# A change to a kernel

A Trainium2 kernel in raw Bass. Each change is traced through the code before it is run; then its result is given, and at the end why.

## The kernel

This version passes the check below. Parts that the changes do not touch are left out, as marked.

~~~python
import concourse.bass as bass
from concourse import mybir
from contextlib import ExitStack
import numpy as np
FP32 = mybir.dt.float32
BF16 = mybir.dt.bfloat16
F32R = mybir.dt.float32r
ALU = mybir.AluOpType
ACT = mybir.ActivationFunctionType
AX = mybir.AxisListType
D = 128
SEQS = 8
L = 512
TOK = SEQS * L
CH = 512
# ... lines 16 to 31 left out
HT = 3
HW = [128, 128, HID - 256]
MLP = 512
MT = MLP // 128
def layernorm_stage(nc, ps, sem, tag, src, dst, ones, eps, src2=None):
    with ExitStack() as c:
# ... lines 38 to 41 left out
        centered = sem(f"centered_{tag}")
        squared = sem(f"squared_{tag}")
# ... lines 44 to 46 left out
        with nc.Block() as block:
            @block.tensor
            def _(pe):
                with pe.Fori(0, SEQS) as i:
                    if src2 is not None:
                        pe.wait_ge(summed, i + 1)
                    nc.tensor.matmul(ps[:, bass.ds(i * CH, CH)], ones[:, :], src(i),
                                     start=True, stop=True).then_inc(mean_done, 1)
                with pe.Fori(0, SEQS) as i:
                    pe.wait_ge(squared, i + 1)
                    nc.tensor.matmul(ps[:, bass.ds(i * CH, CH)], ones[:, :], sq[:, bass.ds(i * CH, CH)],
                                     start=True, stop=True).then_inc(var_done, 1)
            @block.vector
            def _(dve):
                if src2 is not None:
                    with dve.Fori(0, SEQS) as i:
                        nc.vector.tensor_tensor(src(i), src(i), src2(i), ALU.add).then_inc(summed, 1)
                with dve.Fori(0, SEQS) as i:
                    dve.wait_ge(mean_done, i + 1)
                    nc.vector.tensor_tensor(dst(i), src(i), ps[:, bass.ds(i * CH, CH)],
                                            ALU.subtract).then_inc(centered, 1)
                with dve.Fori(0, SEQS) as i:
                    dve.wait_ge(std_done, i + 1)
                    nc.vector.reciprocal(sd[:, bass.ds(i * CH, CH)],
                                         sd[:, bass.ds(i * CH, CH)]).then_inc(rstd_done, 1)
                with dve.Fori(0, SEQS) as i:
                    dve.wait_ge(rstd_done, i + 1)
                    nc.vector.tensor_tensor(dst(i), dst(i), sd[:, bass.ds(i * CH, CH)], ALU.mult)
            @block.scalar
            def _(act):
                with act.Fori(0, SEQS) as i:
                    act.wait_ge(centered, i + 1)
                    nc.scalar.activation(sq[:, bass.ds(i * CH, CH)], dst(i), ACT.Square).then_inc(squared, 1)
                with act.Fori(0, SEQS) as i:
# ... lines 81 to 87 stand in the diff
        HALF = 64
        CHUNKS = L // HALF
        VSTEP = 128 + DK
        PASSES = 4
        TOTAL = SEQS * PASSES
# ... lines 93 to 108 left out
        q = sb("q", [128, 2, L])
        qd = sb("qd", [128, 2, L])
        kz = sb("kz", [128, 2, 4, L])
        kv = sb("kv", [128, 2, TPS, 256])
        ksq = sb("ksq", [128, TPS, 128])
        krs = sb("krs", [128, TPS, HEADS])
        kg = sb("kg", [128, TPS, HEADS])
# ... lines 116 to 126 stand in the diff
        gamma_ready = sem("ret_gamma_ready")
        ln_ready = sem("ret_ln_ready")
        power_done = sem("ret_power_done")
        tables_ready = sem("ret_tables_ready")
        w_ready = sem("ret_w_ready")
        vz_zeroed = sem("ret_vz_zeroed")
        item_done = sem("ret_item_done")
# ... lines 134 to 148 left out
        state_done = sem("ret_state_done")
        held_ready = sem("ret_held_ready")
        y_read = sem("ret_y_read")
        out_read = sem("ret_out_read")
        added = sem("ret_added")
# ... lines 154 to 172 stand in the diff
        def bank(*item):
            return PG[use[item] % 2]
        def emptied(pe, *item):
            n = use[item] - 2
            if n < 0:
                return
            what, b, k = order[n]
            if what == "kv":
                pe.wait_ge(kv_read, 2 * b + k + 1)
            elif what == "q":
                pe.wait_ge(q_read, b + 1)
# ... lines 184 to 190 stand in the diff
            b, p = divmod(u, PASSES)
            return b, p // 2, p % 2
# ... lines 193 to 204 stand in the diff
                    pool.wait_ge(q_read, b + 1)
                    if b >= 2:
                        pool.wait_ge(crossed, b - 1)
                    nc.gpsimd.tensor_tensor(qd[:, b % 2, :].rearrange("p (c t) -> p c t", t=HALF),
                                            q[:, b % 2, :].rearrange("p (c t) -> p c t", t=HALF),
                                            qdec[:, :].unsqueeze(1).broadcast_to([128, CHUNKS, HALF]),
                                            ALU.mult).then_inc(qd_ready, 1)
                def decayed_k(b):
                    pool.wait_ge(kg_ready, b + 1)
                    if b:
                        pool.wait_ge(item_done, use[("state", b - 1, 1)] + 1)
                    nc.gpsimd.tensor_tensor(kd[:, :, :].rearrange("p t (h d) -> p t h d", d=DK),
                                            kv[:, b % 2, :, 0:128].rearrange("p t (h d) -> p t h d", d=DK),
                                            kg[:, :, :].unsqueeze(3).broadcast_to([128, TPS, HEADS, DK]),
                                            ALU.mult).then_inc(kd_ready, 1)
                def diagonal(b):
                    pool.wait_ge(state_done, (CHUNKS - 1) * (b + 1))
                    if b >= 2:
                        pool.wait_ge(crossed, b - 1)
# ... lines 224 to 244 stand in the diff
                    b, tp, rp = place(u)
                    pe.wait_ge(k_read, b + 1)
                    if u >= 2:
# ... lines 248 to 259 left out
                def weigh(u):
                    b, tp, rp = place(u)
                    pe.wait_ge(at_ready, 2 * u + 2)
                    if u % PASSES == 0:
# ... lines 264 to 278 left out
                def across(b):
                    pe.wait_ge(held_ready, b + 1)
                    pe.wait_ge(qd_ready, b + 1)
                    for n in range(1, CHUNKS):
                        last = nc.tensor.matmul(PY[n % 2][:, n // 2 * HALF:(n // 2 + 1) * HALF],
# ... lines 284 to 291 stand in the diff
                                                wkv[:, :], start=True, stop=True)
                    last.then_inc(item_done, 1)
                def columns(what, b):
                    emptied(pe, what, b, 0)
                    nc.tensor.matmul(bank(what, b, 0), wq[:, :] if what == "q" else wkv[:, 0:128], xn(b),
                                     start=True, stop=True).then_inc(item_done, 1)
                def states(b):
                    emptied(pe, "state", b, 0)
                    emptied(pe, "state", b, 1)
                    pe.wait_ge(kd_ready, b + 1)
                    for n in range(CHUNKS - 1):
                        f, t = n % 2, n // 2
                        r = slice(f * HALF, (f + 1) * HALF)
                        last = nc.tensor.matmul(bank("state", b, f)[:, t * 128:(t + 1) * 128], kd[r, t, :],
                                                kv[r, b % 2, t, 128:256], start=True, stop=True)
                    last.then_inc(item_done, 2)
                def output(b):
                    emptied(pe, "out", b, 0)
# ... lines 310 to 336 stand in the diff
                steps = [0]
                def link(ins):
                    steps[0] += 1
                    ins.then_inc(prep, 1)
                    dve.wait_ge(prep, steps[0])
                def decayed(u):
# ... lines 343 to 346 left out
                    for rr in range(2):
                        nc.vector.tensor_tensor(at[:, u % 3, rr, :].rearrange("p (t a) -> p t a", t=2),
                                                PS[2 * rp + rr].rearrange("p (t a) -> p t a", t=2),
                                                decay[:, 2 * rp + rr, :, :].rearrange("p i t -> p (i t)").unsqueeze(
                                                    1).broadcast_to([128, 2, 4 * HALF]), ALU.mult).then_inc(at_ready, 1)
                def sum_squares(b):
                    dve.wait_ge(ksq_done, b + 1)
                    nc.vector.tensor_reduce(krs[:, :, :], ksq[:, :, :].rearrange("p t (h d) -> p t h d", d=DK),
                                            AX.X, ALU.add).then_inc(ksum_done, 1)
                def inverse(b):
# ... lines 357 to 361 left out
                    nc.vector.tensor_tensor(kg[:, :, :], krs[:, :, :],
                                            kdec[:, :].unsqueeze(1).broadcast_to([128, TPS, HEADS]),
                                            ALU.mult).then_inc(kg_ready, 1)
                def values(b):
                    if b >= 2:
                        dve.wait_ge(weighed, PASSES * (b - 1))
                    for t in range(TPS):
                        out = vz[:, b % 2, t, :].rearrange("p (i a) -> p i a", a=VSTEP)[:, :, 0:128]
                        v = kv[:, b % 2, t, 128:256].rearrange("p (r i d) -> p i r d", r=4, d=DK)
                        s = krs[:, t, :].rearrange("p (r i) -> p i r", r=4)
                        last = nc.vector.tensor_tensor(out.rearrange("p i (r a) -> p i r a", r=4)[:, :, :, 0:DK], v,
                                                       s.unsqueeze(3).broadcast_to([128, 4, 4, DK]), ALU.mult)
# ... lines 374 to 382 stand in the diff
                        else:
# ... lines 384 to 389 stand in the diff
                wk3 = wkv[:, 0:128].rearrange("p (h d) -> p h d", d=DK)
                link(nc.vector.tensor_reduce(small[:, :], wk3, AX.X, ALU.add))
# ... lines 392 to 397 stand in the diff
                nc.vector.tensor_scalar(gam[:, :], gam[:, :], 2.0 ** -64, None, ALU.max).then_inc(gamma_ready, 1)
                nc.vector.memset(vz[:, :, :, :], 0.0).then_inc(vz_zeroed, 1)
                dve.wait_ge(power_done, 1)
                nc.vector.tensor_tensor(decay[:, :, :, :].rearrange("p r i t -> p (r i) t"),
                                        decay[:, :, :, :].rearrange("p r i t -> p (r i) t"),
                                        seen[:, :].unsqueeze(1).broadcast_to([128, HEADS, HALF]),
# ... lines 404 to 420 stand in the diff
                def copy_rows(b, k):
                    act.wait_ge(item_done, use[("kv", b, k)] + 1)
                    if b >= 2 and k == 0:
                        act.wait_ge(vz_ready, b - 1)
                        act.wait_ge(item_done, use[("state", b - 2, 1)] + 1)
                    nc.scalar.activation(kv[:, b % 2, 2 * k:2 * k + 2, :].rearrange("p t a -> p (t a)"),
                                         bank("kv", b, k), ACT.Copy).then_inc(kv_read, 1)
                def square(b):
                    act.wait_ge(kv_read, 2 * b + 2)
                    if b:
                        act.wait_ge(ksum_done, b)
                    nc.scalar.activation(ksq[:, :, :], kv[:, b % 2, :, 0:128], ACT.Square).then_inc(ksq_done, 1)
                def deviation(b):
# ... lines 434 to 439 stand in the diff
                        act.wait_ge(scores_done, PASSES * (b - 1))
                        act.wait_ge(qd_ready, b - 1)
                    nc.scalar.activation(q[:, b % 2, :], bank("q", b, 0), ACT.Copy).then_inc(q_read, 1)
                def copy_k(b):
                    act.wait_ge(item_done, use[("k", b, 0)] + 1)
                    if b >= 2:
                        act.wait_ge(scores_done, PASSES * (b - 1))
                    for i in range(4):
                        last = nc.scalar.activation(kz[:, b % 2, i, :], bank("k", b, 0), ACT.Copy,
                                                    scale=pick[:, i:i + 1])
                    last.then_inc(k_read, 1)
                def copy_y(b):
                    act.wait_ge(crossed, b + 1)
                    if b:
                        act.wait_ge(item_done, use[("out", b - 1, 0)] + 1)
                    both = ps[:, 4 * CH:6 * CH].rearrange("p (f a) -> p f a", f=2)[:, :, 0:TPS * HALF]
                    for f in range(2):
                        last = nc.scalar.activation(y[:, :, f, :],
                                                    both[:, f, :].rearrange("p (n t) -> p n t", t=HALF), ACT.Copy)
                    last.then_inc(y_read, 1)
                def copy_out(b):
                    act.wait_ge(item_done, use[("out", b, 0)] + 1)
                    if b:
                        act.wait_ge(added, b)
                    nc.scalar.activation(po[:, :], bank("out", b, 0), ACT.Copy).then_inc(out_read, 1)
                act.wait_ge(neg_ready, 1)
                nc.scalar.activation(gam[:, :], gam[:, :], ACT.Exp).then_inc(exp_ready, 1)
                act.wait_ge(gamma_ready, 1)
                nc.scalar.activation(lng[:, :], gam[:, :], ACT.Ln).then_inc(ln_ready, 1)
                act.wait_ge(ln_ready, 1)
                for h in range(HEADS):
                    nc.scalar.activation(decay[:, h // 4, h % 4, :], lag[:, :], ACT.Exp, scale=lng[:, h:h + 1])
# ... lines 472 to 493 stand in the diff
        def sb(name, shape, dt=FP32):
            return c.enter_context(nc.sbuf_tensor(f"sm_{name}", shape, dt))
        LEAD = 8
        STEPS = QUADS * TPS
        TOTAL = SEQS * STEPS
# ... lines 499 to 506 left out
        for u in range(-21, TOTAL + 24):
# ... lines 508 to 518 left out
        rope = sb("rope", [128, 4, L])
        raw = sb("raw", [128, 4, L])
        hi = sb("hi", [128, 2, L], F32R)
        lo = sb("lo", [128, 2, L], F32R)
        qs = sb("qs", [128, 2, QUADS, L], F32R)
        ks = sb("ks", [128, 2, QUADS, L], F32R)
# ... lines 525 to 527 left out
        pt = sb("pt", [128, RING, 4, L])
        yt = sb("yt", [128, 2, L])
        rden = sb("rden", [128, 2, TPS, 4])
        yn = sb("yn", [128, TPS, HEADS, DK])
        yd = sb("yd", [128, L])
        loaded = sem("sm_loaded")
# ... lines 534 to 536 left out
        item_done = sem("sm_item_done")
# ... lines 538 to 562 left out
        order = [items[u] for u in sorted(items)]
        def emptied(engine, n):
            what, b, k = order[n]
            if what == "rows":
                engine.wait_ge(raw_ready, 4 * b + k + 1)
            elif what == "values":
                engine.wait_ge(v_ready, b + 1)
            elif what == "maxima":
                engine.wait_ge(mt_ready, b * QUADS + k + 1)
            elif what == "across":
                engine.wait_ge(yn_ready, b * QUADS + k + 1)
            elif what == "back":
                engine.wait_ge(yd_ready, b + 1)
            else:
                engine.wait_ge(out_read, b + 1)
# ... lines 578 to 580 left out
        with nc.Block() as block:
            @block.sync
            def _(sp):
                for dst, name in ((wp[:, :, :], "sm_wp"), (bp[:, :], "sm_bp"), (rope[:, :, :], "c_rope"),
                                  (wv[:, :], "sm_wv"), (wo[:, :], "sm_wo"), (bo[:, :], "sm_bo")):
                    sp.dma_start(dst, w[name]).then_inc(loaded, 16)
                sp.dma_start(bv[:, :], w["sm_bv"].partition_broadcast(128)).then_inc(loaded, 16)
# ... lines 588 to 622 left out
            def _(pool):
                nc.gpsimd.memset(ks[:, :, :, :].bitcast(FP32), 0.0).then_inc(zeroed, 1)
                nc.gpsimd.memset(unit, 1.0).then_inc(zeroed, 1)
                pool.wait_ge(loaded, 112)
                for b in range(SEQS):
                    for t in range(2):
                        for s in range(2):
                            kind = 2 * t + s
                            pool.wait_ge(raw_ready, 4 * b + kind + 1)
                            nc.gpsimd.tensor_tensor(raw[:, kind, :], raw[:, kind, :], rope[:, kind, :],
                                                    ALU.mult).then_inc(turned, 1)
                        pool.wait_ge(turned, 4 * b + 2 * t + 2)
                        nc.gpsimd.tensor_tensor(raw[:, 2 * t, :], raw[:, 2 * t, :], raw[:, 2 * t + 1, :],
                                                ALU.add).then_inc(rot_ready, 1)
                        pool.wait_ge(hi_ready, 2 * b + t + 1)
                        if b:
                            pool.wait_ge(rows_loaded[t], 12 * 16 * b)
                        nc.gpsimd.tensor_tensor(lo[:, t, :], raw[:, 2 * t, :], hi[:, t, :].bitcast(FP32),
                                                ALU.subtract).then_inc(lo_ready, 1)
            @block.tensor
            def _(pe):
# ... lines 644 to 721 left out
            def _(dve):
# ... lines 723 to 773 left out
            def _(act):
# ... lines 775 to 829 left out
def transformer_stage(nc, ps, sem, w, xa, ones, eps, ident):
    with ExitStack() as c:
        def sb(name, shape, dt=FP32):
            return c.enter_context(nc.sbuf_tensor(f"tr_{name}", shape, dt))
# ... lines 834 to 872 left out
        on = sb("on", [128, 2, CH])
# ... lines 874 to 876 left out
        xsq = sb("xsq", [128, L])
        rst = sb("rst", [128, L])
        cor = sb("cor", [128, L])
# ... lines 880 to 921 left out
        centered = sem("tr_centered")
        squared = sem("tr_squared")
        lnv_done = sem("tr_lnv_done")
        rst_ready = sem("tr_rst_ready")
        var_read = sem("tr_var_read")
        refined = sem("tr_refined")
        normed = sem("tr_normed")
# ... lines 929 to 947 left out
        turns, use = [], {}
# ... lines 949 to 973 left out
        def emptied(pe, turn):
# ... lines 975 to 999 left out
        def bank(turn):
            return PT[use[turn] % 2]
# ... lines 1002 to 1006 left out
        with nc.Block() as block:
            @block.sync
            def _(sp):
# ... lines 1010 to 1088 left out
            def _(pool):
# ... lines 1090 to 1100 left out
                def scale(n, i):
# ... lines 1102 to 1106 left out
                def add(n, i):
# ... lines 1108 to 1154 left out
            def _(pe):
# ... lines 1156 to 1243 left out
                        last = nc.tensor.transpose(bank(("on", n, f))[:, i * 128:(i + 1) * 128],
                                                   on[:, f, i * 128:(i + 1) * 128], ident[:, :])
# ... lines 1246 to 1262 left out
                def mean(j):
                    emptied(pe, ("mean", j))
                    pe.wait_ge(xf_loaded, 32 * (j + 1))
                    nc.tensor.matmul(bank(("mean", j)), ones[:, :], xf[:, :], start=True, stop=True).then_inc(turn_done, 1)
                def variance(j):
                    emptied(pe, ("var", j))
                    pe.wait_ge(squared, j + 1)
                    nc.tensor.matmul(bank(("var", j)), ones[:, :], xsq[:, :], start=True, stop=True).then_inc(turn_done, 1)
# ... lines 1271 to 1332 left out
            def _(dve):
# ... lines 1334 to 1382 left out
                def normalize(n, f):
                    dve.wait_ge(pv_done, n + 1)
                    dve.wait_ge(rr_ready, n + 1)
                    if f == 0 and n:
                        dve.wait_ge(turn_done, use[("on", n - 1, 1)] + 1)
                    r = rr[:, :, :].rearrange("p e (i f) -> p e i f", f=2)[:, :, :, f]
                    nc.vector.tensor_tensor(on[:, f, :].rearrange("p (e i d) -> p e i d", e=2, d=DH),
                                            PV[f].rearrange("p (e i d) -> p e i d", e=2, d=DH),
                                            r.unsqueeze(3).broadcast_to([128, 2, 4, DH]),
                                            ALU.mult).then_inc(on_ready, 1)
                def residual(h):
                    dve.wait_ge(turn_done, use[("wo", h)] + 1)
                    cols = slice(h % (2 * SEQS) * 2 * TILE, (h % (2 * SEQS) + 1) * 2 * TILE)
                    nc.vector.tensor_tensor(xa[:, cols], xa[:, cols], bank(("wo", h))[:, 0:2 * TILE],
                                            ALU.add).then_inc(xb_ready, 1)
                def center(j):
                    dve.wait_ge(turn_done, use[("mean", j)] + 1)
                    if j:
                        dve.wait_ge(turn_done, use[("val", j - 1, HT - 1)] + 1)
                    nc.vector.tensor_tensor(xc[:, :], xf[:, :], bank(("mean", j)), ALU.subtract).then_inc(centered, 1)
                def correction(j):
                    dve.wait_ge(rst_ready, j + 1)
                    if j:
                        dve.wait_ge(normed, j)
                    nc.vector.scalar_tensor_tensor(cor[:, :], bank(("var", j)), eps[:, 0:1], rst[:, :], ALU.add,
                                                   ALU.mult).then_inc(var_read, 1)
# ... lines 1409 to 1456 left out
            def _(act):
# ... lines 1458 to 1501 left out
                def inverse_norms(n):
# ... lines 1503 to 1506 left out
                    nc.scalar.activation(rn[:, n % 2, :, :].rearrange("p a h -> p (a h)"), ln[:, :], ACT.Exp,
                                         scale=-0.5).then_inc(rn_ready, 1)
# ... lines 1509 to 1522 left out
                def square_x(j):
                    act.wait_ge(centered, j + 1)
                    nc.scalar.activation(xsq[:, :], xc[:, :], ACT.Square).then_inc(squared, 1)
                def inverse_deviation(j):
                    act.wait_ge(turn_done, use[("var", j)] + 1)
                    if j:
                        act.wait_ge(normed, j)
                    nc.scalar.activation(rst[:, :], bank(("var", j)), ACT.Ln, bias=eps[:, 0:1]).then_inc(lnv_done, 1)
                    act.wait_ge(lnv_done, j + 1)
                    nc.scalar.activation(rst[:, :], rst[:, :], ACT.Exp, scale=-0.5).then_inc(rst_ready, 1)
                def affine(j):
# ... lines 1534 to 1536 left out
                    nc.scalar.activation(xc[:, :], xc[:, :], ACT.Identity, bias=lnb[:, 0:1],
                                         scale=lng[:, 0:1]).then_inc(xn_ready, 1)
                def gelu(j, i):
# ... lines 1540 to 1542 left out
                    nc.scalar.activation(hb[0:HW[i], i, :], bank(("gate", j, i))[0:HW[i], :], ACT.Gelu,
                                         bias=b1[0:HW[i], HT + i:HT + i + 1]).then_inc(gelu_done, 1)
# ... lines 1545 to 1597 left out
def mlp_stage(nc, ps, sem, w, xn, xr, xcat, ones4, eps):
    with ExitStack() as c:
        def sb(name, shape, dt=FP32):
            return c.enter_context(nc.sbuf_tensor(f"ml_{name}", shape, dt))
# ... lines 1602 to 1616 left out
        rst = sb("rst", [128, CH])
        cor = sb("cor", [128, 2, CH])
        res = sb("res", [128, CH])
        loaded = sem("ml_loaded")
# ... lines 1621 to 1632 left out
        centered = sem("ml_centered")
        squared = sem("ml_squared")
# ... lines 1635 to 1637 left out
        rst_ready = sem("ml_rst_ready")
# ... lines 1639 to 1643 left out
        stored = sem("ml_stored")
        PERIODS = SEQS + 3
        def bank(k):
            return ps[:, k * CH:(k + 1) * CH]
        def is_seq(i):
            return 0 <= i < SEQS
        with nc.Block() as block:
            @block.sync
            def _(sp):
                sp.dma_start(wf[:, :], w["ml_wf"]).then_inc(loaded, 16)
                sp.dma_start(wp[:, :, :], w["ml_wp"]).then_inc(loaded, 16)
                sp.dma_start(lnw[:, :], w["ml_lnw"]).then_inc(loaded, 16)
                sp.dma_start(lnb[:, :], w["ml_lnb"]).then_inc(loaded, 16)
                for i in range(SEQS):
                    sp.wait_ge(out_ready, i + 1)
                    sp.dma_start(xcat[:, i * CH:(i + 1) * CH], xr(i)).then_inc(stored, 16)
                sp.wait_ge(stored, 16 * SEQS)
            @block.gpsimd
            def _(pool):
# ... lines 1663 to 1691 left out
            def _(pe):
# ... lines 1693 to 1700 left out
                def mean(i):
                    pe.wait_ge(gsum_done, i + 1)
                    if i:
                        pe.wait_ge(centered, MT * i)
                    for k in range(2):
                        last = nc.tensor.matmul(bank(4), ones4[:, :], gs[:, i % 2, k, :], start=(k == 0), stop=(k == 1))
                    last.then_inc(mean_done, 1)
                def variance(i):
                    pe.wait_ge(ssum_done, i + 1)
                    if i:
                        pe.wait_ge(cor_ready, i)
                    for k in range(2):
                        last = nc.tensor.matmul(bank(5), ones4[:, :], ss[:, k, :], start=(k == 0), stop=(k == 1))
                    last.then_inc(var_done, 1)
                def output(i):
                    pe.wait_ge(centered, MT * (i + 1))
# ... lines 1717 to 1741 left out
            def _(dve):
# ... lines 1743 to 1747 left out
                def center(i):
                    dve.wait_ge(mean_done, i + 1)
                    for j in range(MT):
                        h = g[:, i % 3, j, :]
                        nc.vector.tensor_tensor(h, h, bank(4), ALU.subtract).then_inc(centered, 1)
                def sum_squares(i):
                    dve.wait_ge(squared, i + 1)
                    if i:
                        dve.wait_ge(var_done, i)
                    nc.vector.tensor_tensor(ss[:, :, :], sq[:, 0:2, :], sq[:, 2:4, :], ALU.add).then_inc(ssum_done, 1)
                def correction(i):
                    dve.wait_ge(rst_ready, i + 1)
                    if i >= 2:
                        dve.wait_ge(scaled_out, i - 1)
                    nc.vector.scalar_tensor_tensor(cor[:, i % 2, :], bank(5), eps[:, 0:1], rst[:, :], ALU.add,
                                                   ALU.mult).then_inc(cor_ready, 1)
                def final(i):
# ... lines 1765 to 1768 left out
                    nc.vector.tensor_tensor(res[:, :], bank(6 + i % 2), cor[:, i % 2, :], ALU.mult).then_inc(scaled_out, 1)
                    dve.wait_ge(scaled_out, i + 1)
                    nc.vector.scalar_tensor_tensor(xr(i), res[:, :], shift[:, 0:1], xr(i), ALU.add,
                                                   ALU.add).then_inc(out_ready, 1)
                dve.wait_ge(loaded, 64)
# ... lines 1774 to 1782 left out
                nc.vector.tensor_tensor(wt[:, :], wf[:, :], neg[:, :], ALU.subtract).then_inc(cut_ready, 1)
# ... lines 1784 to 1787 left out
                nc.vector.tensor_tensor(m, m, neg[:, :], ALU.subtract).then_inc(cut_ready, 1)
                dve.wait_ge(shift_done, 1)
                link(nc.vector.tensor_copy(shift[:, :], bank(4)[:, 0:1]))
                nc.vector.tensor_tensor(wp[:, :, :], wp[:, :, :], lnw[:, :].unsqueeze(2).broadcast_to([128, MT, 128]),
                                        ALU.mult).then_inc(scaled, 1)
# ... lines 1793 to 1801 left out
            @block.scalar
            def _(act):
                def high(i):
                    if i >= 2:
                        act.wait_ge(fc_done, MT * (i - 1))
                    nc.scalar.activation(xhi[:, i % 2, :], xn(i), ACT.Copy).then_inc(hi_ready, 1)
# ... lines 1808 to 1813 left out
                def square(i):
                    act.wait_ge(centered, MT * (i + 1))
                    if i:
                        act.wait_ge(ssum_done, i)
                    nc.scalar.activation(sq[:, :, :].rearrange("p j t -> p (j t)"),
                                         g[:, i % 3, :, :].rearrange("p j t -> p (j t)"),
                                         ACT.Square).then_inc(squared, 1)
                def inverse(i):
# ... lines 1822 to 1824 left out
                    nc.scalar.activation(rst[:, :], bank(5), ACT.Ln, bias=eps[:, 0:1]).then_inc(ln_done, 1)
                    act.wait_ge(ln_done, i + 1)
                    nc.scalar.activation(rst[:, :], rst[:, :], ACT.Exp, scale=-0.5).then_inc(rst_ready, 1)
                high(0)
                for t in range(PERIODS):
                    if is_seq(t + 1):
                        high(t + 1)
                    if is_seq(t):
                        gelu(t)
                    if is_seq(t - 1):
                        square(t - 1)
                    if is_seq(t - 2):
                        nc.scalar.preload_act_table_set("natural_log_exp_and_others")
                        inverse(t - 2)
def program(nc, w, out):
    ctx = ExitStack()
    with ctx:
        def sem(name):
            return ctx.enter_context(nc.semaphore(name))
        def sb(name, shape, dt=FP32):
            return ctx.enter_context(nc.sbuf_tensor(name, shape, dt))
        xa = sb("xa", [128, TOK])
        ones = sb("ones", [128, 128])
        ones4 = sb("ones4", [128, 128])
        eps = sb("eps", [128, 1])
# ... lines 1850 to 1880 stand in the diff
            with nc.Block() as block:
                @block.sync
                def _(sp):
                    sp.dma_start(xr[:, :], kept).then_inc(x_back, 16)
                    sp.wait_ge(x_back, 16)
            layernorm_stage(nc, ps, sem, "b", plain(xr), plain(xa), ones, eps, src2=plain(xa))
            softmax_stage(nc, ps, sem, w, plain(xa), plain(xr), ident)
            mlp_stage(nc, ps, sem, w, plain(xa), plain(xr), out, ones4, eps)
def constants():
# ... lines 1890 to 1899 left out
    t["c_ident"] = np.eye(128, dtype=f)
# ... lines 1901 to 1914 left out
    pos = np.arange(L, dtype=f)
# ... lines 1916 to 1918 left out
    power = (pos - L // 2) / f(WIN // 2)
# ... lines 1920 to 1994 left out
~~~

## The check

Each version is built for the chip and then run in the instruction-level simulator with its race detector on. The run must end, and the outputs must be finite and agree with the reference within bounds. A version can fail by a data race, a semaphore race, a deadlock, NaN or inf, wrong values, a read of memory that it has not written, or a refusal by the build. The simulator fills memory that was never written with NaN and refuses most reads of bytes that still belong to an earlier tile.

## Change 1, to the kernel above

~~~diff
--- before.py
+++ after.py
@@ -81,7 +81,7 @@
                     act.wait_ge(var_done, i + 1)
                     nc.scalar.activation(sd[:, bass.ds(i * CH, CH)], ps[:, bass.ds(i * CH, CH)], ACT.Sqrt,
                                          bias=eps[:, 0:1]).then_inc(std_done, 1)
-def retention_stage(nc, ps, sem, w, xn, xr, eps):
+def retention_stage(nc, ps, sem, w, xn, xr, kept, ones, eps, ident):
     with ExitStack() as c:
         def sb(name, shape, dt=FP32):
             return c.enter_context(nc.sbuf_tensor(f"ret_{name}", shape, dt))
@@ -116,11 +116,25 @@
         kd = sb("kd", [128, TPS, 128])
         vz = sb("vz", [128, 2, TPS, 4 * VSTEP])
         at = sb("at", [128, 3, 2, CH])
+        gain = sb("gain", [128, 2, CH])
         state = sb("state", [128, CHUNKS - 1, 128])
         held = sb("held", [128, 2, CHUNKS - 1, 128])
         y = sb("y", [128, TPS, 2, HALF])
         po = sb("po", [128, L])
+        xsq = sb("xsq", [128, L])
+        rst = sb("rst", [128, L])
+        cor = sb("cor", [128, L])
         loaded = sem("ret_loaded")
+        x_loaded = sem("ret_x_loaded")
+        centered = sem("ret_centered")
+        squared = sem("ret_squared")
+        lnv_done = sem("ret_lnv_done")
+        rst_ready = sem("ret_rst_ready")
+        var_read = sem("ret_var_read")
+        refined = sem("ret_refined")
+        normed = sem("ret_normed")
+        gain_read = sem("ret_gain_read")
+        stored = sem("ret_stored")
         prep = sem("ret_prep")
         neg_ready = sem("ret_neg_ready")
         exp_ready = sem("ret_exp_ready")
@@ -154,19 +168,25 @@
         PS = [ps[:, j * CH:(j + 1) * CH] for j in range(4)]
         PY = [ps[:, (4 + f) * CH:(5 + f) * CH] for f in range(2)]
         PG = [ps[:, (6 + g) * CH:(7 + g) * CH] for g in range(2)]
-        LOADS = 16 * 11
+        LOADS = 16 * 12
+        def is_seq(b):
+            return 0 <= b < SEQS
         order, use = [], {}
-        for u in range(-PASSES, TOTAL + 2):
+        for u in range(-2 * PASSES, TOTAL + 2):
             b, p = divmod(u, PASSES)
-            if p == 0 and b + 1 < SEQS:
+            if p == 0 and is_seq(b + 1):
                 order += [("kv", b + 1, 0), ("kv", b + 1, 1)]
-            if p == 1 and b + 1 < SEQS:
+            if p == 0 and is_seq(b + 2):
+                order.append(("mean", b + 2, 0))
+            if p == 1 and is_seq(b + 1):
                 order.append(("q", b + 1, 0))
-            if p == 1 and b >= 1:
+            if p == 1 and is_seq(b - 1):
                 order.append(("out", b - 1, 0))
-            if p == 2 and b + 1 < SEQS:
+            if p == 1 and is_seq(b + 2):
+                order.append(("var", b + 2, 0))
+            if p == 2 and is_seq(b + 1):
                 order.append(("k", b + 1, 0))
-            if p == 3 and b + 1 < SEQS:
+            if p == 3 and is_seq(b + 1):
                 order += [("state", b + 1, 0), ("state", b + 1, 1)]
         for n, item in enumerate(order):
             use[item] = n
@@ -184,7 +204,11 @@
             elif what == "k":
                 pe.wait_ge(k_read, b + 1)
             elif what == "state":
-                pe.wait_ge(state_done, (CHUNKS - 1) * (b + 1) - k)
+                pe.wait_ge(gain_read, 2 * b + k + 1)
+            elif what == "mean":
+                pe.wait_ge(centered, b + 1)
+            elif what == "var":
+                pe.wait_ge(var_read, b + 1)
             else:
                 pe.wait_ge(out_read, b + 1)
         def place(u):
@@ -193,12 +217,22 @@
         with nc.Block() as block:
             @block.sync
             def _(sp):
+                def load_x(b):
+                    sp.dma_start(xr(b), w["x"][:, b * L:(b + 1) * L]).then_inc(x_loaded, 16)
+                load_x(0)
                 for dst, name in ((gam[:, HEADS:HEADS + 1], "ret_lgp"), (lag[:, :], "c_lag"), (left[:, :], "c_left"),
                                   (ahead[:, :], "c_ahead"), (wq[:, :], "ret_wq"), (wkv[:, :], "ret_wkv"),
                                   (seen[:, :], "c_seen"), (pick[:, :], "c_quad"), (blocks[:, :], "c_blocks"),
                                   (wo[:, :], "ret_wo")):
                     sp.dma_start(dst, w[name]).then_inc(loaded, 16)
                 sp.dma_start(gam[:, 0:HEADS], w["log_gamma"].partition_broadcast(128)).then_inc(loaded, 16)
+                sp.dma_start(ident[:, :], w["c_ident"]).then_inc(loaded, 16)
+                for b in range(1, SEQS):
+                    load_x(b)
+                for b in range(SEQS):
+                    sp.wait_ge(added, b + 1)
+                    sp.dma_start(kept[:, b * L:(b + 1) * L], xr(b)).then_inc(stored, 16)
+                sp.wait_ge(stored, 16 * SEQS)
             @block.gpsimd
             def _(pool):
                 def decayed_q(b):
@@ -224,21 +258,32 @@
                     nc.gpsimd.tensor_tensor(held[:, b % 2, :, :], state[:, :, :],
                                             blocks[:, :].unsqueeze(1).broadcast_to([128, CHUNKS - 1, 128]),
                                             ALU.mult).then_inc(held_ready, 1)
+                def normalize(b):
+                    pool.wait_ge(var_read, b + 1)
+                    nc.gpsimd.tensor_tensor(cor[:, :], cor[:, :], rst[:, :], ALU.mult).then_inc(refined, 1)
+                    pool.wait_ge(refined, 3 * b + 1)
+                    nc.gpsimd.tensor_scalar(cor[:, :], cor[:, :], -0.5, 1.5, ALU.mult, ALU.add).then_inc(refined, 1)
+                    pool.wait_ge(refined, 3 * b + 2)
+                    nc.gpsimd.tensor_tensor(cor[:, :], cor[:, :], rst[:, :], ALU.mult).then_inc(refined, 1)
+                    pool.wait_ge(refined, 3 * b + 3)
+                    nc.gpsimd.tensor_tensor(xn(b), xn(b), cor[:, :], ALU.mult).then_inc(normed, 1)
                 def residual(b):
                     pool.wait_ge(out_read, b + 1)
                     nc.gpsimd.tensor_tensor(xr(b), xr(b), po[:, :], ALU.add).then_inc(added, 1)
-                pool.wait_ge(tables_ready, 1)
-                for u in range(-PASSES, TOTAL + 2):
+                for u in range(-2 * PASSES, TOTAL + 3):
                     b, p = divmod(u, PASSES)
-                    if p == 1 and b + 1 < SEQS:
+                    if u == -PASSES:
+                        pool.wait_ge(tables_ready, 1)
+                    if p == 1 and is_seq(b + 1):
                         decayed_q(b + 1)
-                    if p == 1 and 0 <= b < SEQS:
+                    if p == 1 and is_seq(b):
                         diagonal(b)
-                    if p == 2 and b + 1 < SEQS:
+                    if p == 2 and is_seq(b + 1):
                         decayed_k(b + 1)
-                    if p == 2 and 0 <= b - 1 < SEQS:
+                    if p == 2 and is_seq(b + 2):
+                        normalize(b + 2)
+                    if p == 2 and is_seq(b - 1):
                         residual(b - 1)
-                residual(SEQS - 1)
             @block.tensor
             def _(pe):
                 def score(u):
@@ -284,8 +329,19 @@
                                                 held[:, b % 2, n - 1, :], qd[:, b % 2, n * HALF:(n + 1) * HALF],
                                                 start=False, stop=True, skip_group_check=True)
                     last.then_inc(crossed, 1)
+                def mean(b):
+                    emptied(pe, "mean", b, 0)
+                    pe.wait_ge(x_loaded, 16 * (b + 1))
+                    nc.tensor.matmul(bank("mean", b, 0), ones[:, :], xr(b), start=True, stop=True).then_inc(item_done, 1)
+                def variance(b):
+                    emptied(pe, "var", b, 0)
+                    pe.wait_ge(squared, b + 1)
+                    nc.tensor.matmul(bank("var", b, 0), ones[:, :], xsq[:, :], start=True,
+                                     stop=True).then_inc(item_done, 1)
                 def rows(b, k):
                     emptied(pe, "kv", b, k)
+                    if k == 0:
+                        pe.wait_ge(normed, b + 1)
                     for t in range(2):
                         t0 = (2 * k + t) * TILE
                         last = nc.tensor.matmul(bank("kv", b, k)[:, t * 256:(t + 1) * 256], xn(b)[:, t0:t0 + TILE],
@@ -310,27 +366,32 @@
                     pe.wait_ge(y_read, b + 1)
                     nc.tensor.matmul(bank("out", b, 0), wo[:, :], y[:, :, :, :].rearrange("p n f t -> p (n f t)"),
                                      start=True, stop=True).then_inc(item_done, 1)
-                pe.wait_ge(loaded, LOADS)
-                pe.wait_ge(w_ready, 1)
-                for u in range(-PASSES, TOTAL + 2):
+                for u in range(-2 * PASSES, TOTAL + 2):
                     b, p = divmod(u, PASSES)
+                    if u == -PASSES:
+                        pe.wait_ge(loaded, LOADS)
+                        pe.wait_ge(w_ready, 1)
                     if 0 <= u < TOTAL:
                         score(u)
-                    if p == 0 and b + 1 < SEQS:
+                    if p == 0 and is_seq(b + 1):
                         rows(b + 1, 0)
                     if 0 <= u - 1 < TOTAL:
                         weigh(u - 1)
-                    if p == 0 and 0 <= b - 1 < SEQS:
+                    if p == 0 and is_seq(b - 1):
                         across(b - 1)
-                    if p == 0 and b + 1 < SEQS:
+                    if p == 0 and is_seq(b + 1):
                         rows(b + 1, 1)
-                    if p == 1 and b + 1 < SEQS:
+                    if p == 0 and is_seq(b + 2):
+                        mean(b + 2)
+                    if p == 1 and is_seq(b + 1):
                         columns("q", b + 1)
-                    if p == 1 and 0 <= b - 1 < SEQS:
+                    if p == 1 and is_seq(b - 1):
                         output(b - 1)
-                    if p == 2 and b + 1 < SEQS:
+                    if p == 1 and is_seq(b + 2):
+                        variance(b + 2)
+                    if p == 2 and is_seq(b + 1):
                         columns("k", b + 1)
-                    if p == 3 and b + 1 < SEQS:
+                    if p == 3 and is_seq(b + 1):
                         states(b + 1)
             @block.vector
             def _(dve):
@@ -374,9 +435,9 @@
                     last.then_inc(vz_ready, 1)
                 def recur(b):
                     for n in range(CHUNKS - 1):
-                        src = bank("state", b, n % 2)[:, n // 2 * 128:(n // 2 + 1) * 128]
+                        src = gain[:, n % 2, n // 2 * 128:(n // 2 + 1) * 128]
                         if n == 0:
-                            dve.wait_ge(item_done, use[("state", b, 1)] + 1)
+                            dve.wait_ge(gain_read, 2 * b + 2)
                             if b:
                                 dve.wait_ge(held_ready, b)
                             nc.vector.tensor_copy(state[:, 0, :], src).then_inc(state_done, 1)
@@ -384,6 +445,15 @@
                             dve.wait_ge(state_done, (CHUNKS - 1) * b + n)
                             nc.vector.scalar_tensor_tensor(state[:, n, :], state[:, n - 1, :], over[:, 0:1], src,
                                                            ALU.mult, ALU.add).then_inc(state_done, 1)
+                def center(b):
+                    dve.wait_ge(item_done, use[("mean", b, 0)] + 1)
+                    nc.vector.tensor_tensor(xn(b), xr(b), bank("mean", b, 0), ALU.subtract).then_inc(centered, 1)
+                def correction(b):
+                    dve.wait_ge(rst_ready, b + 1)
+                    if b:
+                        dve.wait_ge(normed, b)
+                    nc.vector.scalar_tensor_tensor(cor[:, :], bank("var", b, 0), eps[:, 0:1], rst[:, :], ALU.add,
+                                                   ALU.mult).then_inc(var_read, 1)
                 dve.wait_ge(loaded, LOADS)
                 link(nc.vector.tensor_scalar(gam[:, :], gam[:, :], -1.0, 80.0, ALU.mult, ALU.min))
                 nc.vector.tensor_scalar(gam[:, :], gam[:, :], -80.0, None, ALU.max).then_inc(neg_ready, 1)
@@ -392,6 +462,7 @@
                 link(nc.vector.tensor_scalar(small[:, :], small[:, :], 1.0 / DK, None, ALU.mult))
                 nc.vector.tensor_tensor(wk3, wk3, small[:, :].unsqueeze(2).broadcast_to([128, HEADS, DK]),
                                         ALU.subtract).then_inc(w_ready, 1)
+                center(0)
                 dve.wait_ge(exp_ready, 1)
                 link(nc.vector.tensor_scalar(gam[:, :], gam[:, :], 1.0, None, ALU.add))
                 link(nc.vector.reciprocal(gam[:, :], gam[:, :]))
@@ -404,17 +475,21 @@
                                         ALU.mult).then_inc(tables_ready, 1)
                 dve.wait_ge(tables_ready, 1)
                 dve.wait_ge(vz_zeroed, 1)
-                for u in range(-PASSES, TOTAL + 2):
+                for u in range(-2 * PASSES, TOTAL + 2):
                     b, p = divmod(u, PASSES)
-                    if p == 2 and b + 1 < SEQS:
+                    if p == 2 and is_seq(b + 1):
                         inverse(b + 1)
                     if 0 <= u < TOTAL:
                         decayed(u)
-                    if p == 0 and 0 <= b < SEQS:
+                    if p == 0 and is_seq(b):
                         recur(b)
-                    if p == 1 and b + 1 < SEQS:
+                    if p == 0 and 0 < b + 2 < SEQS:
+                        center(b + 2)
+                    if p == 1 and is_seq(b + 1):
                         sum_squares(b + 1)
-                    if p == 2 and b + 1 < SEQS:
+                    if p == 2 and is_seq(b + 2):
+                        correction(b + 2)
+                    if p == 2 and is_seq(b + 1):
                         values(b + 1)
             @block.scalar
             def _(act):
@@ -434,6 +509,24 @@
                     act.wait_ge(ksum_done, b + 1)
                     nc.scalar.activation(krs[:, :, :], krs[:, :, :], ACT.Sqrt, scale=1.0 / DK,
                                          bias=eps[:, 0:1]).then_inc(kstd_done, 1)
+                def square_x(b):
+                    act.wait_ge(centered, b + 1)
+                    if b:
+                        act.wait_ge(item_done, use[("var", b - 1, 0)] + 1)
+                    nc.scalar.activation(xsq[:, :], xn(b), ACT.Square).then_inc(squared, 1)
+                def inverse_deviation(b):
+                    act.wait_ge(item_done, use[("var", b, 0)] + 1)
+                    if b:
+                        act.wait_ge(normed, b)
+                    nc.scalar.activation(rst[:, :], bank("var", b, 0), ACT.Ln, bias=eps[:, 0:1]).then_inc(lnv_done, 1)
+                    act.wait_ge(lnv_done, b + 1)
+                    nc.scalar.activation(rst[:, :], rst[:, :], ACT.Exp, scale=-0.5).then_inc(rst_ready, 1)
+                def copy_states(b):
+                    act.wait_ge(item_done, use[("state", b, 1)] + 1)
+                    if b:
+                        act.wait_ge(state_done, (CHUNKS - 1) * b)
+                    for f, n in ((0, 4 * 128), (1, 3 * 128)):
+                        nc.scalar.activation(gain[:, f, 0:n], bank("state", b, f)[:, 0:n], ACT.Copy).then_inc(gain_read, 1)
                 def copy_q(b):
                     act.wait_ge(item_done, use[("q", b, 0)] + 1)
                     if b >= 2:
@@ -472,22 +565,29 @@
                 nc.scalar.activation(qdec[:, :], ahead[:, :], ACT.Exp, scale=lng[:, HEADS:HEADS + 1])
                 nc.scalar.activation(over[:, :], ahead[:, HALF - 1:HALF], ACT.Exp, scale=lng[:, HEADS:HEADS + 1])
                 nc.scalar.activation(kdec[:, :], lng[:, 0:HEADS], ACT.Exp, scale=left[:, 0:1]).then_inc(power_done, 1)
-                for u in range(-PASSES, TOTAL + 2):
+                for u in range(-2 * PASSES, TOTAL + 2):
                     b, p = divmod(u, PASSES)
-                    if p == 0 and b + 1 < SEQS:
+                    if p == 0 and is_seq(b):
+                        copy_states(b)
+                    if p == 0 and is_seq(b + 1):
                         copy_rows(b + 1, 0)
-                    if p == 0 and 0 <= b - 1 < SEQS:
+                    if p == 0 and is_seq(b - 1):
                         copy_y(b - 1)
-                    if p == 0 and b + 1 < SEQS:
+                    if p == 0 and is_seq(b + 1):
                         copy_rows(b + 1, 1)
                         square(b + 1)
-                    if p == 1 and b + 1 < SEQS:
+                    if p == 0 and is_seq(b + 2):
+                        square_x(b + 2)
+                    if p == 1 and is_seq(b + 1):
                         copy_q(b + 1)
-                    if p == 1 and 0 <= b - 1 < SEQS:
+                    if p == 1 and is_seq(b - 1):
                         copy_out(b - 1)
-                    if p == 1 and b + 1 < SEQS:
+                    if p == 1 and is_seq(b + 1):
                         deviation(b + 1)
-                    if p == 2 and b + 1 < SEQS:
+                    if p == 2 and is_seq(b + 2):
+                        nc.scalar.preload_act_table_set("natural_log_exp_and_others")
+                        inverse_deviation(b + 2)
+                    if p == 2 and is_seq(b + 1):
                         copy_k(b + 1)
 def softmax_stage(nc, ps, sem, w, xn, xr, ident):
     with ExitStack() as c:
@@ -1850,31 +1950,18 @@
         ident = sb("ident", [128, 128])
         ps = ctx.enter_context(nc.psum_tensor("ps", [128, 8 * CH], FP32))
         kept = nc.dram_tensor("kept", (128, TOK), FP32, kind="Internal").ap()
-        x_loaded = sem("x_loaded")
-        x_kept = sem("x_kept")
         x_back = sem("x_back")
         def plain(buf):
             return lambda i: buf[:, bass.ds(i * L, L)]
         with ExitStack() as part:
             xr = part.enter_context(nc.sbuf_tensor("xr", [128, TOK], FP32))
             with nc.Block() as block:
-                @block.sync
-                def _(sp):
-                    sp.dma_start(xr[:, :], w["x"]).then_inc(x_loaded, 16)
-                    sp.dma_start(ident[:, :], w["c_ident"]).then_inc(x_loaded, 16)
-                    sp.wait_ge(x_loaded, 32)
                 @block.vector
                 def _(dve):
                     nc.vector.memset(ones[:, :], 1.0 / D)
                     nc.vector.memset(ones4[:, :], 1.0 / MLP)
                     nc.vector.memset(eps[:, :], LN_EPS)
-            layernorm_stage(nc, ps, sem, "a", plain(xr), plain(xa), ones, eps)
-            retention_stage(nc, ps, sem, w, plain(xa), plain(xr), eps)
-            with nc.Block() as block:
-                @block.sync
-                def _(sp):
-                    sp.dma_start(kept, xr[:, :]).then_inc(x_kept, 16)
-                    sp.wait_ge(x_kept, 16)
+            retention_stage(nc, ps, sem, w, plain(xa), plain(xr), kept, ones, eps, ident)
         transformer_stage(nc, ps, sem, w, xa, ones, eps, ident)
         with ExitStack() as part:
             xr = part.enter_context(nc.sbuf_tensor("xr2", [128, TOK], FP32))
~~~

### Trace

1. Hunks in order.
   - `retention_stage` takes `kept, ones, eps, ident`.
   - New SBUF: `gain` [128,2,512], `xsq`, `rst`, `cor` [128,512]. Ten new semaphores, `x_loaded` and `stored` among them.
   - `LOADS` becomes 16*12. `order` starts at -8 and gains `mean` and `var` items on the two PG banks.
   - `emptied`: "state" now waits on `gain_read`, with new arms for mean and var.
   - SP: eight `load_x`, `c_ident`, then eight stores to `kept`.
   - Pool: `normalize`; `residual` now comes from the loop. PE: `mean`, `variance`, and a `normed` wait in `rows`.
   - DVE: `recur` reads `gain`; `center` and `correction` are new. ACT: `square_x`, `inverse_deviation`, `copy_states`.
   - `program`: the whole-x load, `layernorm_stage` "a" and the store block are removed.

2. Bank order. By hand: u=-8 gives mean0 (n=0); u=-7 var0 (1); u=-4 kv0,0 (2), kv0,1 (3), mean1 (4); u=-3 q0 (5), var1 (6); u=-2 k0 (7); u=-1 state0,0 (8), state0,1 (9). PE issues in the same order: rows, rows, mean; then columns q, output, variance; then k; then states. The kv0,0 item needs `centered` 1 and kv0,1 needs `var_read` 1, both produced earlier. Each non-state item adds 1 to `item_done` and a state pair adds 2, so `use[...]+1` is exact.

3. Does the start deadlock? PE runs `mean(0)` before any `loaded` wait. DVE sets up `neg_ready` and `w_ready`, then `center(0)` waits for `item_done` 1. ACT waits `exp_ready`-side work, `gamma_ready` and `ln_ready`, and DVE supplies these after `center(0)`, which needs only PE. PE `variance(0)` then waits `squared` 1, which ACT issues after its preamble. Pool waits `tables_ready` only at u=-4, so `normalize(0)` at u=-6 proceeds once DVE reaches `correction(0)`. `if p == 0 and 0 < b + 2 < SEQS` skips the second center(0). No cycle.

4. A middle trip, b=2. At u=8: PE `rows(3,0)` needs `gain_read` 5 and `normed` 4. ACT runs `copy_states(2)` first, after `state_done` 14, which `recur(1)` reached at u=4. Pool `normalize(3)` ran at u=6. PE mean(4) needs kv_read 7, given by `copy_rows(3,0)`. DVE `center(4)` follows `recur(2)`, which needs `held_ready` 2 from `diagonal(1)` at u=5. At u=9 output(1) has mean(4)'s bank and needs `centered` 5, issued at u=8. Then var(4) has q(3)'s bank and waits `q_read` 4. No circular wait here.

5. The last trip. out7 comes at u=33 (b=8, p=1) and pool reaches u=34, so `is_seq(b - 1)` runs `residual(7)`. SP then gets `added` 8 and waits `stored` 128, the full total. That wait is met only by all eight stores, so it is unambiguous.

6. Reuse of `gain`, `rst`, `cor`, `xsq`. `copy_states(b)` overwrites `gain` after `state_done` 7b, when all seven reads of the previous item are finished. `rst` and `cor` are both rewritten only after `normed` b. Pool's chain waits `refined` 3b+1, 3b+2 and 3b+3, and `normed` follows the last read of `cor`. `xsq` is rewritten after the previous var matmul. The var bank is read by ACT's Ln and then by DVE after `rst_ready`, which follows `lnv_done`, so the two reads do not meet. These places are ordered.

7. Removed block: its `sp.wait_ge(x_loaded, 32)` covered the sum of both DMAs, so its target could be met only by everything. What stands in its place? SP issues `load_x(0)`, twelve DMAs on `loaded`, then `for b in range(1, SEQS): load_x(b)`. Each does `.then_inc(x_loaded, 16)`, with no wait on SP anywhere among the eight.

8. The consumer: `pe.wait_ge(x_loaded, 16 * (b + 1))` before `ones[:, :], xr(b)`. For b=0 the target is 16. The increment comes as one per SDMA engine on up to 16 engines that finish independently. An engine that has finished its shares of load 0, the tables and load 1 can post its second +1 while another engine still owes load 0's. Nothing on the printed lines makes load 1 wait for load 0.

9. Would issue order close it? The Trainium skill's DMA page states that completion is not FIFO per issuing engine. It also says two DMAs in flight on one semaphore let `sem >= 16*(k+1)` pass before DMA k has fully landed, and asks for one semaphore per in-flight slot. For b=1 the target 32 can take increments from load 2 in the same way, and loads 1 to 7 follow one another directly. Only b=7, target 128, is the full total. So waits 16 to 112 can each be met by different increments.

10. Is there another guard on `xr(b)`? `center(b)` and `residual(b)` reach it through `item_done` of the mean matmul, and thus through the same wait. No other semaphore covers the load before the mean matmul reads it. The consequence in data would be a matmul reading bytes still being written; the root is the shared semaphore.

11. Legality and space. `kept[:, b * L:...]` is DRAM, written from SBUF. Pool's new operands `cor`, `rst` and `xn` are all SBUF. `correction` takes one PSUM tensor, with `rst` in SBUF. `ones` and `eps` are written by the preceding Block. Growth is 4+2+2+2 = 10 KiB per partition, small against what the listed buffers suggest (roughly 130 KiB), so space is not the concern. Each of the four bank groups in `states` is written to disjoint columns as before, and only 4*128 and 3*128 columns are copied, so no unwritten columns are read.

12. Weighing. The arithmetic, bank rotation and start-up hold together. The fault found is the partial waits on `x_loaded` with eight unserialised DMAs behind it, present on every schedule as an ambiguity of the increments; stale data would be only possible. A detector that takes DMA completions as unordered should report the semaphore first. The remaining chance is that same-queue completions are treated as ordered. The forecast is a semaphore race.

Verdict before the run: it fails with a semaphore race (chance of passing: 17 in 100).

### Result

The version failed with a semaphore race.

~~~text
SemaphoreRace: SP (I-83) increments semaphore 102:ret_x_loaded from 16 to 32 and is not ordered after PE (I-260)'s wait for it >= 16, which can be met by SP (I-70) (incremented it to 16) and also by this update: on hardware the wait may pass after either.
~~~

## Trying a fix

Steps 7 to 9 found it. SP I-70 is `load_x(0)` (0 to 16), SP I-83 is `load_x(1)` (16 to 32), and PE I-260 is `mean(0)`'s wait. Each load must follow its predecessor's completion; a wait inside `load_x` supplies that without new semaphores.

~~~diff
--- before.py
+++ after.py
@@ -219,4 +219,6 @@
             def _(sp):
                 def load_x(b):
+                    if b:
+                        sp.wait_ge(x_loaded, 16 * b)
                     sp.dma_start(xr(b), w["x"][:, b * L:(b + 1) * L]).then_inc(x_loaded, 16)
                 load_x(0)
~~~

Load b is issued only after SP has seen 16 * b, so its increments follow every increment that PE's wait for 16 * b counted. SP waits only on its own earlier DMAs there, so no cycle forms, and no semaphore or buffer is added. The eight stores share `stored`, but only the full 128 is awaited. The remaining risk is a second fault hidden by this one, perhaps in left-out lines or numerical bounds. Chance of passing: 85 in 100.

The patched version passed the check.

The run confirms the cure for the simulator; the patched version was not run on a chip. `load_x` now gives up the overlap of the eight loads with each other. Not proven as the only way: the cause's "must follow its predecessor's completion" is too strong, since waiting in `mean` for the full total, 128, would also remove the ambiguity and keep that overlap.

## Why change 1 failed

The deciding rule is in the Trainium skill's DMA page: the increment of 16 is a sum of +1s from engines that finish independently, so DMAs in flight together must not share a semaphore behind partial targets. The earlier kernel was protected by `sp.wait_ge(x_loaded, 32)`, the total of its two DMAs. A chip could be harmed: the page reports stale partitions in this pattern, so the mean matmul may read part of `xr(b)` before it lands.

The trace in hindsight. The forecast was right, by the true cause, and steps 7 to 9 decided it. False steps: step 3, "`gamma_ready` and `ln_ready`, and DVE supplies these": `ln_ready` is incremented by ACT's own `Ln` activation, and the `Exp` behind `exp_ready` waits for `neg_ready`, which DVE increments before `center(0)`, not after it. Step 11, "Each of the four bank groups in `states`": two banks hold seven groups, four in one and three in the other. The "roughly 130 KiB" of step 11 rested partly on left-out shapes. The result settles step 12's doubt: in judging a wait, the check does not treat the increments of one semaphore by DMAs in flight together from one issuing engine as ordered. The pass of the patched version supports the conclusions on deadlock, space and bank order, since it adds only a wait on SP.

To carry over. When one large load is split into several DMAs, check that each wait on a shared DMA semaphore asks for the full total of everything that may be in flight on it; otherwise partial targets need separate semaphores or a wait before the next issue.
